# A change to a kernel

A Trainium2 kernel in Tile for eight cores. Each change is traced through the code before it is run; then its result is given, and at the end why.

## The inputs

From the reference program:

~~~python
kernel_name = 'mk_seq_postln_d1_jaxref_r8_73e5c8'
~~~

The reference program's inputs, by name, type and shape, before any split over the cores:

~~~text
L0_attn_x: bfloat16 [2, 1024, 256]
L0_attn_w_dkv: bfloat16 [256, 64]
L0_attn_w_kr: bfloat16 [256, 64]
L0_attn_w_uk: bfloat16 [64, 2048]
L0_attn_w_uv: bfloat16 [64, 2048]
L0_attn_w_dq: bfloat16 [256, 192]
L0_attn_w_qr: bfloat16 [192, 1024]
L0_attn_w_uq: bfloat16 [192, 2048]
L0_attn_w_o: bfloat16 [2048, 256]
L0_ffn_w1: bfloat16 [682, 256]
L0_ffn_w3: bfloat16 [682, 256]
L0_ffn_w2: bfloat16 [256, 682]
~~~

## The kernel

This version passes the check below. Lines that stand in the diff are not repeated here, as marked.

~~~python
import numpy as np
import ml_dtypes
from contextlib import ExitStack
import concourse.bass as bass
import concourse.tile as tile
from concourse import mybir
BF = mybir.dt.bfloat16
HF = mybir.dt.float16
F32 = mybir.dt.float32
ACT = mybir.ActivationFunctionType
ALU = mybir.AluOpType
AX = mybir.AxisListType
S = 1024
D = 256
TOK = 256
HID = 682
HS = 86
# ... lines 18 to 23 stand in the diff
        "L0_attn_x": ("core_a", None, None),
        "L0_attn_w_uq": (None, ALL8),
        "L0_attn_w_uk": (None, ALL8),
        "L0_attn_w_uv": (None, ALL8),
        "L0_attn_w_o": (ALL8, None),
        "L0_ffn_w2": (ALL8, None),
    }
def _tables():
    inv = 1.0 / 10000.0 ** (np.arange(0, 64, 2, dtype=np.float32) / 64.0)
    ang = np.arange(S, dtype=np.float32)[:, None] * inv[None, :].astype(np.float32)
    cc = np.repeat(np.cos(ang).T, 2, axis=0)
    ss = np.repeat(np.sin(ang).T, 2, axis=0)
    ss[0::2] *= -1.0
    full = np.stack([np.concatenate([cc, cc]), np.concatenate([ss, ss])], axis=1)
    keys = np.concatenate([full[0:64, :, 0:512], full[64:128, :, 512:1024]], axis=0)
    return np.ascontiguousarray(full).astype(np.float16), np.ascontiguousarray(keys).astype(np.float16)
def kernel(tc: tile.TileContext, ins: dict, outs: list) -> None:
    nc = tc.nc
    x = ins["L0_attn_x"]
    g = lambda n: ins["L0_attn_" + n]
    f = lambda n: ins["L0_ffn_" + n]
    out = outs[0]
    groups = [list(range(8))]
    full_np, keys_np = _tables()
    table = nc.inline_tensor(full_np, name="rope_tab")
    ktable = nc.inline_tensor(keys_np, name="rope_keys")
    eye_h = nc.inline_tensor(np.eye(128, dtype=np.float16), name="eye_h")
    eye_b = nc.inline_tensor(np.eye(128, dtype=ml_dtypes.bfloat16), name="eye_b")
    mk = np.ones((8, 128), np.float32)
    mk[7, 0:6] = 0.0
    mask_t = nc.inline_tensor(mk, name="mask_t")
# ... lines 55 to 63 stand in the diff
        eyeh = cp.tile([128, 128], HF, name="eyeh")
# ... lines 65 to 103 stand in the diff
        for i, n in enumerate(("w1", "w3")):
            nc.sync.dma_start(out=w13[:, i, :], in_=f(n)[bass.ds(hoff, HS), :])
# ... lines 106 to 136 stand in the diff
        def swap(dst, src, eng):
            d = dst.rearrange("p (i two) -> p i two", two=2)
            v = src.rearrange("p (i two) -> p i two", two=2)
            for b in range(2):
                eng.tensor_copy(d[:, :, b], v[:, :, 1 - b])
        wks = cp.tile([128, 2, 64], BF, name="wks")
# ... lines 143 to 236 stand in the diff
        part_all = cp.tile([128, 8, 3], F32, name="part_all")
# ... lines 238 to 297 stand in the diff
            st = wp.tile([128, 6], F32, name="st")
# ... lines 299 to 377 stand in the diff
~~~

## The check

Each version is built for the chip and then run in the instruction-level simulator with its race detector on. The run must end, and the outputs must be finite and agree with the reference within bounds. A version can fail by a data race, a semaphore race, a deadlock, NaN or inf, wrong values, a read of memory that it has not written, or a refusal by the build. The simulator fills memory that was never written with NaN and refuses most reads of bytes that still belong to an earlier tile. Tile gives a tile its slot at its first write; tiles of one tag take their slots in the order in which the code first writes them, while other ready work may be reordered; a deadlock over slots is found when the kernel is built.

## Change 1, to the kernel above

~~~diff
--- before.py
+++ after.py
@@ -18,6 +18,9 @@
 SHIFT = 60.0
 SCALE = float(1.0 / np.sqrt(np.float32(192.0)))
 EPS = 1e-5
+L_LO = float(np.exp(-60.0))
+L_HI = float(np.exp(80.0))
+BIAS = -SHIFT
 ALL8 = ("core_a", "core_b", "hbm")
 def input_shard_spec():
     return {
@@ -55,9 +58,8 @@
     with ExitStack() as es:
         cp = es.enter_context(tc.sbuf_pool(name="const", bufs=1))
         wp = es.enter_context(tc.sbuf_pool(name="work", bufs=2))
-        ppool = es.enter_context(tc.sbuf_pool(name="pt", bufs=4))
+        ppool = es.enter_context(tc.sbuf_pool(name="pt", bufs=5))
         psS = es.enter_context(tc.psum_pool(name="psS", bufs=2))
-        psA = es.enter_context(tc.psum_pool(name="psA", bufs=1))
         psB = es.enter_context(tc.psum_pool(name="psB", bufs=1))
         xb = [cp.tile([128, 4, 256], BF, name=f"xb{i}") for i in range(2)]
         eyeb = cp.tile([128, 128], BF, name="eyeb")
@@ -65,39 +67,34 @@
         wuqs = cp.tile([128, 2, 256], BF, name="wuqs")
         wuks = cp.tile([64, 256], BF, name="wuks")
         wk = cp.tile([128, 2, 192], BF, name="wk")
-        wdq = cp.tile([128, 2, 256], BF, name="wdq")
+        wdq = cp.tile([128, 2, 192], BF, name="wdq")
         kt = cp.tile([128, 2, 512], HF, name="kt")
         qt = cp.tile([128, 2, TOK], HF, name="qt")
         wqr = cp.tile([128, 1024], BF, name="wqr")
-        wqr2 = cp.tile([128, 1024], BF, name="wqr2")
-        wqr2r = cp.tile([128, 1024], BF, name="wqr2r")
+        wqr2 = cp.tile([64, 1024], BF, name="wqr2")
         wqrs = cp.tile([128, 1024], BF, name="wqrs")
+        wqr2s = cp.tile([64, 1024], BF, name="wqr2s")
         wuvs = cp.tile([64, 256], BF, name="wuvs")
         wos = cp.tile([128, 2, 256], BF, name="wos")
         w13 = cp.tile([HS, 2, 256], BF, name="w13")
         w2s = cp.tile([32, 688], BF, name="w2s")
         xo = cp.tile([128, 2, 256], BF, name="xo")
         mask = cp.tile([128, 1], F32, name="mask")
-        nc.sync.dma_start(out=xb[0][:], in_=x[0, 0:512].rearrange("(t p) d -> p t d", p=128))
-        nc.sync.dma_start(out=xb[1][:], in_=x[0, 512:1024].rearrange("(t p) d -> p t d", p=128))
-        nc.scalar.dma_start(out=eyeb[:], in_=eye_b[:, :])
-        nc.scalar.dma_start(out=wuqs[:, 0, :], in_=g("w_uq")[0:128, :])
-        nc.scalar.dma_start(out=wuqs[0:64, 1, :], in_=g("w_uq")[128:192, :])
-        nc.scalar.dma_start(out=wuqs[64:128, 1, :], in_=g("w_uq")[128:192, :])
-        nc.scalar.dma_start(out=wuks[:], in_=g("w_uk")[:, :])
+        nc.sync.dma_start(out=eyeb[:], in_=eye_b[:, :])
+        nc.scalar.dma_start(out=xb[0][:], in_=x[0, 0:512].rearrange("(t p) d -> p t d", p=128))
+        nc.sync.dma_start(out=wuqs[:, 0, :], in_=g("w_uq")[0:128, :])
+        nc.sync.dma_start(out=wuqs[0:64, 1, :], in_=g("w_uq")[128:192, :])
+        nc.sync.dma_start(out=wuks[:], in_=g("w_uk")[:, :])
+        nc.scalar.dma_start(out=xb[1][:], in_=x[0, 512:1024].rearrange("(t p) d -> p t d", p=128))
+        nc.scalar.dma_start(out=wdq[:], in_=g("w_dq").rearrange("(c p) n -> p c n", p=128))
+        nc.scalar.dma_start(out=wqr[:], in_=g("w_qr")[0:128, :])
         nc.sync.dma_start(out=wk[:, :, 0:64], in_=g("w_kr").rearrange("(c p) n -> p c n", p=128))
         nc.sync.dma_start(out=wk[:, :, 64:128], in_=g("w_dkv").rearrange("(c p) n -> p c n", p=128))
-        nc.scalar.dma_start(out=wdq[:, :, 0:192], in_=g("w_dq").rearrange("(c p) n -> p c n", p=128))
-        nc.sync.dma_start(out=wqr[:], in_=g("w_qr")[0:128, :])
         nc.sync.dma_start(out=kt[:], in_=ktable[:, :, :])
-        nc.sync.dma_start(out=wqr2[0:64, :], in_=g("w_qr")[128:192, :])
-        nc.sync.dma_start(out=wqr2r[64:128, :], in_=g("w_qr")[128:192, :])
         pid = nc.sync.partition_id()
         off = (pid % 4) * TOK
+        nc.sync.dma_start(out=wqr2[:], in_=g("w_qr")[128:192, :])
         nc.sync.dma_start(out=qt[:], in_=table[:, :, bass.ds(off, TOK)])
-        nc.sync.dma_start(out=eyeh[:], in_=eye_h[:, :])
-        nc.sync.dma_start(out=wuvs[:], in_=g("w_uv")[:, :])
-        nc.sync.dma_start(out=wos[:], in_=g("w_o").rearrange("(h p) n -> p h n", p=128))
         hoff = nc.s_assert_within(pid * HS - (pid // 7) * 6, 0, HID - HS,
                                   skip_runtime_bounds_check_because="pid <= 7, and pid // 7 takes the last slice back to HID - HS")
         nc.gpsimd.memset(w2s[:, 602:608], 0.0)
@@ -106,31 +103,50 @@
         nc.sync.dma_start(out=w2s[:, 0:602], in_=f("w2")[:, 0:602])
         nc.sync.dma_start(out=w2s[:, 608:688], in_=f("w2")[:, 602:682])
         nc.sync.dma_start(out=mask[:], in_=mask_t[bass.ds(pid, 1), :].rearrange("a p -> p a"))
+        nc.sync.dma_start(out=wuvs[:], in_=g("w_uv")[:, :])
+        nc.sync.dma_start(out=wos[:], in_=g("w_o").rearrange("(h p) n -> p h n", p=128))
+        nc.sync.dma_start(out=eyeh[:], in_=eye_h[:, :])
         nc.sync.dma_start(out=xo[:], in_=x[0, bass.ds(off, TOK), :].rearrange("(t p) d -> p t d", p=128))
         mhalf = cp.tile([128, 1], F32, name="mhalf")
         nc.gpsimd.memset(mhalf[:], -0.5)
         ones = cp.tile([128, 128], F32, name="ones")
         nc.gpsimd.memset(ones[:], 1.0)
-        nshift = cp.tile([128, 1], F32, name="nshift")
-        nc.gpsimd.memset(nshift[:], -SHIFT)
+        warm = cp.tile([128, 1], F32, name="warm")
+        nc.scalar.activation(warm[:], mhalf[:], ACT.Exp)
         pid_pe = nc.tensor.partition_id()
         off_pe = (pid_pe % 4) * TOK
+        es.enter_context(tc.manual_schedule(engines={mybir.EngineType.PE}))
+        def s_tile(dt=F32):
+            return psS.tile([128, 2, 512], dt, name="ps_s")
+        def bank(tag, shape, dt=F32):
+            return psB.tile(shape, dt, name="ps_" + tag)
         wqk_all = cp.tile([128, 8, 256], HF, name="wqk_all")
         wvo_all = cp.tile([128, 8, 256], HF, name="wvo_all")
         wqk_own = cp.tile([128, 256], HF, name="wqk_own")
-        tT = cp.tile([128, 640], BF, name="tT")
-        p = psA.tile([128, 640], BF, name="ps_a")
+        tT = cp.tile([128, 512], BF, name="tT")
+        xT = cp.tile([128, 2, S], BF, name="xT")
+        def x_t(n):
+            p = s_tile(BF)
+            for c in range(2):
+                for t in range(4):
+                    nc.tensor.transpose(p[:, c, t * 128:(t + 1) * 128], xb[n][:, t, c * 128:(c + 1) * 128], eyeb[:])
+            nc.vector.tensor_copy(xT[:, 0, n * 512:(n + 1) * 512], p[:, 0, :])
+            nc.scalar.copy(xT[:, 1, n * 512:(n + 1) * 512], p[:, 1, :])
+        p = bank("L", [128, 512], BF)
         for h in range(2):
-            for r in range(2):
-                nc.tensor.transpose(p[:, (h * 2 + r) * 128:(h * 2 + r + 1) * 128], wuqs[:, r, h * 128:(h + 1) * 128], eyeb[:])
-            nc.tensor.transpose(p[:, 512 + h * 64:576 + h * 64], wuks[:, h * 128:(h + 1) * 128], eyeb[0:64, 0:64])
+            nc.tensor.transpose(p[:, h * 192:h * 192 + 128], wuqs[:, 0, h * 128:(h + 1) * 128], eyeb[:])
+            nc.tensor.transpose(p[:, h * 192 + 128:h * 192 + 192], wuqs[0:64, 1, h * 128:(h + 1) * 128], eyeb[0:64, 0:64])
+            nc.tensor.transpose(p[:, 384 + h * 64:448 + h * 64], wuks[:, h * 128:(h + 1) * 128], eyeb[0:64, 0:64])
         nc.vector.tensor_copy(tT[:], p[:])
-        p = psB.tile([128, 2, 128], F32, name="ps_l")
-        for r in range(2):
-            for h in range(2):
-                nc.tensor.matmul(p[:, r, (1 - h) * 64:(2 - h) * 64], tT[:, (h * 2 + r) * 128:(h * 2 + r + 1) * 128],
-                                 tT[:, 512 + h * 64:576 + h * 64], start=True, stop=True)
-        nc.vector.tensor_copy(wqk_own[:], p[:].rearrange("p r n -> p (r n)"))
+        x_t(0)
+        p = bank("L", [128, 2, 128])
+        for h in range(2):
+            nc.tensor.matmul(p[:, 0, (1 - h) * 64:(2 - h) * 64], tT[:, h * 192:h * 192 + 128], tT[:, 384 + h * 64:448 + h * 64], start=True, stop=True)
+        for h in range(2):
+            nc.tensor.matmul(p[0:64, 1, (1 - h) * 64:(2 - h) * 64], tT[:, h * 192 + 128:h * 192 + 192], tT[:, 384 + h * 64:448 + h * 64], start=True, stop=True)
+        nc.gpsimd.memset(wqk_own[64:128, 128:256], 0.0)
+        nc.vector.tensor_copy(wqk_own[:, 0:128], p[:, 0, :])
+        nc.vector.tensor_copy(wqk_own[0:64, 128:256], p[0:64, 1, :])
         with tc.collective(replica_groups=groups, shared_outs=[wqk_all[:]], sems=1) as cc:
             inc = cc.remote_dma_broadcast_einops(wqk_all[:], wqk_own[:], remote_sem=cc.sems[0], repeat="R p f -> S p R f")
             cc.wait_inc(cc.sems[0], inc, acquire=[wqk_all[:]])
@@ -143,94 +159,114 @@
         for c in range(2):
             swap(wks[:, c, :], wk[:, c, 0:64], nc.gpsimd)
         nc.gpsimd.tensor_copy(wk[:, :, 128:192], wk[:, :, 64:128])
-        nc.gpsimd.tensor_copy(wdq[:, :, 192:256], wdq[:, :, 128:192])
         for hf in range(2):
             sl = slice(hf * 512, hf * 512 + 512)
             swap(wqrs[:, sl], wqr[:, sl], nc.gpsimd)
-            swap(wqr2[64:128, sl], wqr2r[64:128, sl], nc.gpsimd)
-        xT = cp.tile([128, 2, S], BF, name="xT")
-        for n in range(2):
-            p = psS.tile([128, 2, 512], BF, name="ps_s")
+            swap(wqr2s[:, sl], wqr2[:, sl], nc.gpsimd)
+        x_t(1)
+        cq = cp.tile([128, 2, TOK], HF, name="cq")
+        pc = bank("A", [128, 2, 256])
+        for m, mm in ((0, 128), (1, 64)):
             for c in range(2):
-                for t in range(4):
-                    nc.tensor.transpose(p[:, c, t * 128:(t + 1) * 128], xb[n][:, t, c * 128:(c + 1) * 128], eyeb[:])
-            nc.vector.tensor_copy(xT[:, 0, n * 512:(n + 1) * 512], p[:, 0, :])
-            nc.scalar.copy(xT[:, 1, n * 512:(n + 1) * 512], p[:, 1, :])
-        cq = cp.tile([128, 2, TOK], HF, name="cq")
-        pc = psA.tile([128, 2, 256], F32, name="ps_a")
-        for m in range(2):
-            for c in range(2):
-                nc.tensor.matmul(pc[:, m, :], wdq[:, c, m * 128:(m + 1) * 128], xT[:, c, bass.ds(off_pe, TOK)], start=c == 0, stop=c == 1)
-        nc.vector.tensor_copy(cq[:], pc[:])
+                nc.tensor.matmul(pc[0:mm, m, :], wdq[:, c, m * 128:m * 128 + mm], xT[:, c, bass.ds(off_pe, TOK)], start=c == 0, stop=c == 1)
+        nc.vector.tensor_copy(cq[:, 0, :], pc[:, 0, :])
+        nc.scalar.copy(cq[0:64, 1, :], pc[0:64, 1, :])
         kn = cp.tile([128, S], HF, name="kn")
         kf = cp.tile([128, S], HF, name="kf")
-        pk = psS.tile([128, 2, 512], F32, name="ps_s")
+        pk = s_tile()
         for i, wsrc in enumerate((wk, wks)):
             for c in range(2):
                 for n in range(2):
                     nc.tensor.matmul(pk[n * 64:n * 64 + 64, i, :], wsrc[:, c, 0:64], xT[:, c, n * 512:(n + 1) * 512], start=c == 0, stop=c == 1)
-        pl = psS.tile([128, 2, 512], F32, name="ps_s")
+        ta = wp.tile([128, 2, 512], HF, name="kta")
+        nc.vector.tensor_tensor(out=ta[:], in0=pk[:], in1=kt[:], op=ALU.mult)
+        pl = s_tile()
         for n in range(2):
             for c in range(2):
                 nc.tensor.matmul(pl[:, n, :], wk[:, c, 64:192], xT[:, c, n * 512:(n + 1) * 512], start=c == 0, stop=c == 1)
-        ta = wp.tile([128, 2, 512], HF, name="kta")
-        nc.vector.tensor_tensor(out=ta[:], in0=pk[:], in1=kt[:], op=ALU.mult)
         nc.scalar.copy(kn[64:128, :], pl[64:128].rearrange("p n k -> p (n k)"))
         nc.vector.tensor_tensor(out=kn[0:64, 0:512], in0=ta[0:64, 0], in1=ta[0:64, 1], op=ALU.add)
         nc.vector.tensor_tensor(out=kf[64:128, 512:1024], in0=ta[64:128, 0], in1=ta[64:128, 1], op=ALU.add)
+        nc.scalar.copy(kf[0:64, :], pl[0:64].rearrange("p n k -> p (n k)"))
         nc.vector.tensor_copy(kn[0:64, 512:1024], kf[64:128, 512:1024])
         nc.vector.tensor_copy(kf[64:128, 0:512], kn[0:64, 0:512])
-        nc.scalar.copy(kf[0:64, :], pl[0:64].rearrange("p n k -> p (n k)"))
         v1 = cp.tile([128, 8, 65], HF, name="v1")
         nc.gpsimd.memset(v1[:, :, 64:65], 1.0)
         def values():
-            pv = psB.tile([128, 8, 64], F32, name="ps_l")
+            pv = bank("O", [128, 8, 64])
             for t in range(8):
                 for c in range(2):
                     nc.tensor.matmul(pv[:, t, :], xT[:, c, t * 128:(t + 1) * 128], wk[:, c, 64:128], start=c == 0, stop=c == 1)
             nc.vector.tensor_copy(v1[:, :, 0:64], pv[:])
-        olat = cp.tile([128, 2, 16, 64], HF, name="olat")
-        lsum = cp.tile([128, 2, 16], F32, name="lsum")
-        qs = {}
-        def qprep(j):
-            ab = psA.tile([128, 2, 512], F32, name="ps_a")
+        qh = [cp.tile([128, 2, 2, 2, 128], HF, name=f"qh{m}") for m in range(4)]
+        def rope_q(j, early):
+            m, i = divmod(j, 2)
             sl = slice(j * 128, (j + 1) * 128)
-            nc.tensor.matmul(ab[:, 0, 0:256], wqr[:, sl], cq[:, 0, :], start=True, stop=False)
-            nc.tensor.matmul(ab[:, 1, 0:256], wqrs[:, sl], cq[:, 0, :], start=True, stop=False)
-            nc.tensor.matmul(ab[:, 0, 0:256], wqr2[0:64, sl], cq[0:64, 1, :], start=False, stop=True)
-            nc.tensor.matmul(ab[:, 1, 0:256], wqr2[64:128, sl], cq[64:128, 1, :], start=False, stop=True)
-            pq = psB.tile([128, 256], F32, name="ps_l")
+            if early:
+                ab = s_tile()[:, :, 0:256]
+            else:
+                ab = bank("A", [128, 2, 256])[:]
+            for k, (u, w) in enumerate(((wqr, wqr2), (wqrs, wqr2s))):
+                nc.tensor.matmul(ab[:, k, :], u[:, sl], cq[:, 0, :], start=True, stop=False)
+                nc.tensor.matmul(ab[:, k, :], w[:, sl], cq[0:64, 1, :], start=False, stop=True)
+            tq = wp.tile([128, 2, 256], HF, name="qta")
+            nc.vector.tensor_tensor(out=tq[:], in0=ab, in1=qt[:], op=ALU.mult)
+            for par in range(2):
+                r = slice(par * 64, par * 64 + 64)
+                t = tq[r].rearrange("p k (b q) -> p k b q", b=2)
+                eng = nc.vector if early else nc.gpsimd
+                eng.tensor_tensor(out=qh[m][r, :, par, i, :], in0=t[:, 0], in1=t[:, 1], op=ALU.add)
+        def lat_q(j):
+            m, i = divmod(j, 2)
+            pq = bank("L", [128, 2, 128])
             nc.tensor.matmul(pq[:], wqk_all[:, j, 0:128], cq[:, 0, :], start=True, stop=False)
             nc.tensor.matmul(pq[:], wqk_all[0:64, j, 128:256], cq[0:64, 1, :], start=False, stop=True)
-            tq = wp.tile([128, 2, 256], HF, name="qta")
-            nc.vector.tensor_tensor(out=tq[:], in0=ab[:, :, 0:256], in1=qt[:], op=ALU.mult)
-            q = cp.tile([128, 2, 256], HF, name=f"qh{j}")
-            nc.gpsimd.tensor_tensor(out=q[0:64, 0, :], in0=tq[0:64, 0, :], in1=tq[0:64, 1, :], op=ALU.add)
-            nc.gpsimd.tensor_tensor(out=q[64:128, 1, :], in0=tq[64:128, 0, :], in1=tq[64:128, 1, :], op=ALU.add)
-            nc.vector.tensor_copy(q[64:128, 0, :], pq[64:128, :])
-            nc.vector.tensor_copy(q[0:64, 1, :], pq[0:64, :])
-            qs[j] = q
-        pts = {}
-        def scores(h, b):
-            q = qs[h // 2]
-            k = kn if h % 2 == 0 else kf
-            pt = ppool.tile([128, 8, 128], BF, name="ptile")
-            ps = psS.tile([128, 8, 128], F32, name="ps_s")
-            for kb in range(8):
-                nc.tensor.matmul(ps[:, kb, :], k[:, kb * 128:(kb + 1) * 128], q[:, h % 2, b * 128:(b + 1) * 128], start=True, stop=True)
-            nc.scalar.activation(pt[:], ps[:], ACT.Exp, bias=nshift[:], scale=SCALE)
-            pts[h] = pt
-        def pvmm(j, b):
-            po = psB.tile([128, 2, 65], F32, name="ps_o")
+            nc.vector.tensor_copy(qh[m][64:128, :, 0, i, :], pq[64:128])
+            nc.vector.tensor_copy(qh[m][0:64, :, 1, i, :], pq[0:64])
+        olat = [[cp.tile([128, 2, 2, 64], HF, name=f"olat{b}{m}") for m in range(4)] for b in range(2)]
+        lsum = cp.tile([128, 2, 4, 2, 2], F32, name="lsum")
+        pts, pos, accs, oTs = {}, {}, {}, {}
+        def chunk(i):
+            return i // 16, (i // 4) % 4, (i // 2) % 2, i % 2
+        def scores(i):
+            b, m, par, kh = chunk(i)
+            k = kf if par else kn
+            ps = psS.tile([128, 4, 256], F32, name="ps_s")
+            for kb in range(4):
+                kk = (kh * 4 + kb) * 128
+                nc.tensor.matmul(ps[:, kb, :], k[:, kk:kk + 128], qh[m][:, b, par, :, :].rearrange("p i q -> p (i q)"), start=True, stop=True)
+            pt = ppool.tile([128, 4, 2, 128], BF, name="ptile")
+            nc.scalar.activation(pt[:].rearrange("p k i q -> p k (i q)"), ps[:], ACT.Exp, bias=BIAS, scale=SCALE)
+            pts[i] = pt
+        def normalize(po, b, m, par):
+            l = lsum[:, b, m, par, :]
+            nc.vector.tensor_copy(l, po[:, :, 64])
+            nc.vector.tensor_tensor(out=olat[b][m][:, :, par, :], in0=po[:, :, 0:64], in1=l.unsqueeze(2).to_broadcast([128, 2, 64]), op=ALU.divide)
+        def pv(i):
+            b, m, par, kh = chunk(i)
+            if kh == 0:
+                pos[0] = bank("O", [128, 2, 65])
+            po = pos[0]
+            pt = pts.pop(i)
+            for u in range(2):
+                for kb in range(4):
+                    nc.tensor.matmul(po[:, u, :], pt[:, kb, u, :], v1[:, kh * 4 + kb, :], start=kh == 0 and kb == 0, stop=kh == 1 and kb == 3)
+            if kh == 1:
+                normalize(po, b, m, par)
+        def o_t(b, m, tag):
+            p = bank(tag, [128, 2, 128], HF)
             for i in range(2):
-                pt = pts.pop(2 * j + i)
-                for kb in range(8):
-                    nc.tensor.matmul(po[:, i, :], pt[:, kb, :], v1[:, kb, :], start=kb == 0, stop=kb == 7)
-            nc.vector.tensor_copy(lsum[:, b, 2 * j:2 * j + 2], po[:, :, 64])
-            rc = wp.tile([128, 2], F32, name="rc")
-            nc.vector.reciprocal(rc[:], lsum[:, b, 2 * j:2 * j + 2])
-            nc.vector.tensor_tensor(out=olat[:, b, 2 * j:2 * j + 2, :], in0=po[:, :, 0:64],
-                                    in1=rc[:].unsqueeze(2).to_broadcast([128, 2, 64]), op=ALU.mult)
+                nc.tensor.transpose(p[:, i, :], olat[b][m][:, i].rearrange("p h l -> p (h l)"), eyeh[:])
+            oT = wp.tile([128, 2, 128], HF, name="oT")
+            nc.vector.tensor_copy(oT[:], p[:])
+            oTs[b, m] = oT
+        def proj(b, m):
+            if m == 0:
+                accs[b] = bank("C", [128, 256])
+                nc.tensor.matmul(accs[b][:], eyeb[:], xo[:, b, :], start=True, stop=False)
+            oT = oTs.pop((b, m))
+            for i in range(2):
+                nc.tensor.matmul(accs[b][:], oT[:, i, :], wvo_all[:, 2 * m + i, :], start=False, stop=m == 3 and i == 1)
         sc = cp.tile([128, 8], F32, name="sc")
         neg = cp.tile([128, 3], F32, name="neg")
         part = cp.tile([128, 3], F32, name="part")
@@ -238,60 +274,63 @@
         ffn_own = cp.tile([128, 536], BF, name="ffn_own")
         ffn_all = cp.tile([128, 8, 536], BF, name="ffn_all")
         w13T = cp.tile([128, 4, 688], BF, name="w13T")
-        def prep_wvo():
-            wuvT = cp.tile([128, 128], BF, name="wuvT")
-            p = psB.tile([128, 128], BF, name="ps_o")
+        wuvT = cp.tile([128, 128], BF, name="wuvT")
+        wvo_own = cp.tile([128, 256], HF, name="wvo_own")
+        q13 = cp.tile([HS, 2, 256], BF, name="q13")
+        q2 = cp.tile([32, 688], BF, name="q2")
+        def gather(dst, src):
+            with tc.collective(replica_groups=groups, shared_outs=[dst[:]], sems=1) as cc:
+                inc = cc.remote_dma_broadcast_einops(dst[:], src[:], remote_sem=cc.sems[0], repeat="R p f -> S p R f")
+                cc.wait_inc(cc.sems[0], inc, acquire=[dst[:]])
+        def abs_sums():
+            nc.gpsimd.memset(part[:], 0.0)
+            ab = wp.tile([128, 688], BF, name="abscr")
+            for i in range(2):
+                nc.scalar.activation(ab[0:HS, 0:256], w13[:, i, :], ACT.Abs, accum_out=part[0:HS, i:i + 1])
+            nc.scalar.activation(ab[0:32, :], w2s[:], ACT.Abs, accum_out=part[0:32, 2:3])
+            nc.vector.tensor_scalar(out=part[:, 0:2], in0=part[:, 0:2], scalar1=mask[:, 0:1], scalar2=None, op0=ALU.mult)
+            gather(part_all, part)
+        def wvo_a():
+            p = bank("L", [128, 128], BF)
             for h in range(2):
                 nc.tensor.transpose(p[:, h * 64:h * 64 + 64], wuvs[:, h * 128:(h + 1) * 128], eyeb[0:64, 0:64])
             nc.vector.tensor_copy(wuvT[:], p[:])
-            p = psB.tile([128, 256], F32, name="ps_o")
+        def wvo_b():
+            p = bank("L", [128, 256])
             for h in range(2):
                 nc.tensor.matmul(p[h * 64:h * 64 + 64, :], wuvT[:, h * 64:h * 64 + 64], wos[:, h, :], start=True, stop=True)
-            wvo_own = cp.tile([128, 256], HF, name="wvo_own")
             nc.vector.tensor_copy(wvo_own[:], p[:])
-            nc.gpsimd.memset(part[:], 0.0)
-            with nc.allow_low_precision(reason="fp32 sums"):
-                for i in range(2):
-                    nc.vector.tensor_reduce(part[0:HS, i:i + 1], w13[:, i, :], axis=AX.X, op=ALU.add, apply_absolute_value=True)
-                nc.vector.tensor_reduce(part[0:32, 2:3], w2s[:], axis=AX.X, op=ALU.add, apply_absolute_value=True)
-            nc.vector.tensor_scalar(out=part[:, 0:2], in0=part[:, 0:2], scalar1=mask[:, 0:1], scalar2=None, op0=ALU.mult)
-            with tc.collective(replica_groups=groups, shared_outs=[wvo_all[:], part_all[:]], sems=1) as cc:
-                inc = cc.remote_dma_broadcast_einops(wvo_all[:], wvo_own[:], remote_sem=cc.sems[0], repeat="R p f -> S p R f")
-                inc += cc.remote_dma_broadcast_einops(part_all[:], part[:], remote_sem=cc.sems[0], repeat="R p f -> S p R f")
-                cc.wait_inc(cc.sems[0], inc, acquire=[wvo_all[:], part_all[:]])
-        def prep_ffn():
+            gather(wvo_all, wvo_own)
+        def scales():
             tot = wp.tile([128, 3], F32, name="tot")
             nc.vector.tensor_reduce(tot[:], part_all[:].rearrange("p r k -> p k r"), axis=AX.X, op=ALU.add)
-            p3 = psB.tile([128, 3], F32, name="ps_o")
+            p3 = bank("L", [128, 3])
             nc.tensor.matmul(p3[:], ones[:], tot[:], start=True, stop=True)
             nc.vector.tensor_scalar(out=sc[:, 0:3], in0=p3[:], scalar1=1.0 / (HID * D), scalar2=None, op0=ALU.mult)
             nc.vector.tensor_scalar(out=sc[:, 3:6], in0=sc[:, 0:3], scalar1=0.5, scalar2=None, op0=ALU.mult)
             nc.vector.tensor_scalar(out=neg[:], in0=sc[:, 0:3], scalar1=-0.5, scalar2=None, op0=ALU.mult)
             nc.vector.tensor_tensor(out=sc[:, 6:7], in0=sc[:, 0:1], in1=sc[:, 1:2], op=ALU.mult)
             nc.vector.tensor_tensor(out=sc[:, 6:7], in0=sc[:, 6:7], in1=sc[:, 5:6], op=ALU.mult)
-            q13 = cp.tile([HS, 2, 256], BF, name="q13")
-            q2 = cp.tile([32, 688], BF, name="q2")
             for i, (src, dst, n) in enumerate(((w13[:, 0, :], q13[:, 0, :], HS), (w13[:, 1, :], q13[:, 1, :], HS), (w2s[:], q2[:], 32))):
                 lo = wp.tile([128, 688], BF, name="lo")
                 m = src.shape[1]
                 nc.vector.tensor_scalar(out=lo[0:n, 0:m], in0=src, scalar1=neg[0:n, i:i + 1], scalar2=None, op0=ALU.is_lt)
-                nc.vector.tensor_scalar(out=dst, in0=src, scalar1=sc[0:n, 3 + i:4 + i], scalar2=None, op0=ALU.is_gt)
-                nc.vector.tensor_tensor(out=dst, in0=dst, in1=lo[0:n, 0:m], op=ALU.subtract)
-            p = psB.tile([128, 4, HS], BF, name="ps_o")
+                nc.vector.scalar_tensor_tensor(out=dst, in0=src, scalar=sc[0:n, 3 + i:4 + i], in1=lo[0:n, 0:m], op0=ALU.is_gt, op1=ALU.subtract)
+        def ffn_a():
+            p = bank("L", [128, 4, HS], BF)
             for i in range(2):
                 for c in range(2):
                     nc.tensor.transpose(p[:, c * 2 + i, :], q13[:, i, c * 128:(c + 1) * 128], eyeb[0:HS, 0:HS])
             nc.vector.tensor_copy(ffn_own[:, 0:344], p[:].rearrange("p a b -> p (a b)"))
-            p = psB.tile([128, 6, 32], BF, name="ps_o")
+        def ffn_b():
+            p = bank("L", [128, 6, 32], BF)
             for k in range(6):
                 m = min(128, 688 - k * 128)
                 nc.tensor.transpose(p[0:m, k, :], q2[:, k * 128:k * 128 + m], eyeb[0:32, 0:32])
             nc.gpsimd.memset(ffn_own[:, 504:536], 0.0)
             nc.vector.tensor_copy(ffn_own[:, 344:504], p[:, 0:5, :].rearrange("p a b -> p (a b)"))
             nc.vector.tensor_copy(ffn_own[0:48, 504:536], p[0:48, 5, :])
-            with tc.collective(replica_groups=groups, shared_outs=[ffn_all[:]], sems=1) as cc:
-                inc = cc.remote_dma_broadcast_einops(ffn_all[:], ffn_own[:], remote_sem=cc.sems[0], repeat="R p f -> S p R f")
-                cc.wait_inc(cc.sems[0], inc, acquire=[ffn_all[:]])
+            gather(ffn_all, ffn_own)
             for a in range(4):
                 nc.gpsimd.tensor_copy(w13T[:, a, :].rearrange("p (r h) -> p r h", r=8), ffn_all[:, :, a * HS:(a + 1) * HS])
         def layernorm(dst, src):
@@ -299,79 +338,90 @@
             mv = wp.tile([128, 2], F32, name="mv")
             nc.vector.bn_stats(st[:], src)
             nc.vector.bn_aggr(mv[:], st[:])
-            ve = wp.tile([128, 1], F32, name="ve")
-            nc.vector.tensor_scalar(out=ve[:], in0=mv[:, 1:2], scalar1=EPS, scalar2=None, op0=ALU.add)
             rs = wp.tile([128, 1], F32, name="rs")
-            nc.gpsimd.tensor_tensor(out=rs[:], in0=ve[:], in1=mhalf[:, 0:1], op=ALU.pow)
+            nc.gpsimd.scalar_tensor_tensor(out=rs[:], in0=mv[:, 1:2], scalar=EPS, in1=mhalf[:, 0:1], op0=ALU.add, op1=ALU.pow)
             nc.vector.tensor_scalar(out=dst, in0=src, scalar1=mv[:, 0:1], scalar2=rs[:], op0=ALU.subtract, op1=ALU.mult)
-        every = [cp.tile([128, 8, 256], BF, name=f"every{b}") for b in range(2)]
-        def tail(b):
-            oT = wp.tile([128, 8, 128], HF, name="oT")
-            p = psA.tile([128, 8, 128], HF, name="ps_a")
-            for j in range(8):
-                nc.tensor.transpose(p[:, j, :], olat[:, b, 2 * j:2 * j + 2, :].rearrange("p h l -> p (h l)"), eyeh[:])
-            nc.vector.tensor_copy(oT[:], p[:])
-            p = psA.tile([128, 256], F32, name="ps_a")
-            for j in range(8):
-                nc.tensor.matmul(p[:], oT[:, j, :], wvo_all[:, j, :], start=j == 0, stop=j == 7)
-            xa = wp.tile([128, 256], F32, name="xa")
-            nc.vector.tensor_tensor(out=xa[:], in0=p[:], in1=xo[:, b, :], op=ALU.add)
-            x1 = wp.tile([128, 256], F32, name="x1")
-            layernorm(x1[:], xa[:])
+        every = [cp.tile([128, 8, 256], BF, name="every0"), cp.tile([128, 8, 264], BF, name="every1")]
+        y = [cp.tile([128, 256], BF, name="y0"), cp.tile([128, 264], BF, name="y1")]
+        st8 = {}
+        def t_norm(b):
             x1h = wp.tile([128, 256], HF, name="x1h")
-            nc.vector.tensor_copy(x1h[:], x1[:])
+            layernorm(x1h[:], accs[b][:])
+            st8[b, "x1h"] = x1h
+        def t_tr(b):
             x1T = wp.tile([128, 2, 128], HF, name="x1T")
-            p = psB.tile([128, 2, 128], HF, name="ps_l")
+            p = bank("L", [128, 2, 128], HF)
             for c in range(2):
-                nc.tensor.transpose(p[:, c, :], x1h[:, c * 128:(c + 1) * 128], eyeh[:])
+                nc.tensor.transpose(p[:, c, :], st8[b, "x1h"][:, c * 128:(c + 1) * 128], eyeh[:])
             nc.vector.tensor_copy(x1T[:], p[:])
-            gT = wp.tile([128, 6, 128], BF, name="gT")
-            th = wp.tile([128, 6, 128], F32, name="th")
-            for half in range(2):
-                p = psA.tile([128, 2, 512], F32, name="ps_a")
-                for kk in range(3):
-                    k = half * 3 + kk
-                    m = min(128, 688 - k * 128)
-                    for i in range(2):
-                        for c in range(2):
-                            nc.tensor.matmul(p[0:m, i, kk * 128:(kk + 1) * 128], w13T[:, c * 2 + i, k * 128:k * 128 + m], x1T[:, c, :], start=c == 0, stop=c == 1)
-                for (lo, hi, m) in ((0, 3, 128),) if half == 0 else ((0, 2, 128), (2, 3, 48)):
-                    hs = slice(half * 3 + lo, half * 3 + hi)
-                    h1 = p[0:m, 0, lo * 128:hi * 128].rearrange("p (k t) -> p k t", t=128)
-                    h3 = p[0:m, 1, lo * 128:hi * 128].rearrange("p (k t) -> p k t", t=128)
-                    nc.scalar.activation(th[0:m, hs, :], h1, ACT.Tanh, scale=sc[0:m, 3:4])
-                    nc.vector.scalar_tensor_tensor(out=th[0:m, hs, :], in0=th[0:m, hs, :], scalar=1.0, in1=h1, op0=ALU.add, op1=ALU.mult)
-                    nc.vector.tensor_tensor(out=gT[0:m, hs, :], in0=th[0:m, hs, :], in1=h3, op=ALU.mult)
-            p = psB.tile([128, 256], F32, name="ps_l")
+            st8[b, "x1T"] = x1T
+            st8[b, "gT"] = wp.tile([128, 6, 128], BF, name="gT")
+        def t_up(b, n, wide):
+            x1T, gT = st8[b, "x1T"], st8[b, "gT"]
+            p = s_tile()[:, :, 0:256] if wide else bank("A", [128, 2, 256])[:]
+            for kk in range(2):
+                k = n * 2 + kk
+                m = min(128, 688 - k * 128)
+                for i in range(2):
+                    for c in range(2):
+                        nc.tensor.matmul(p[0:m, i, kk * 128:(kk + 1) * 128], w13T[:, c * 2 + i, k * 128:k * 128 + m], x1T[:, c, :], start=c == 0, stop=c == 1)
+            th = wp.tile([128, 2, 128], F32, name="th")
+            for (lo, hi, m) in ((0, 2, 128),) if n < 2 else ((0, 1, 128), (1, 2, 48)):
+                h1 = p[0:m, 0, lo * 128:hi * 128].rearrange("p (k t) -> p k t", t=128)
+                h3 = p[0:m, 1, lo * 128:hi * 128].rearrange("p (k t) -> p k t", t=128)
+                nc.scalar.activation(th[0:m, lo:hi, :], h1, ACT.Tanh, scale=sc[0:m, 3:4])
+                nc.vector.scalar_tensor_tensor(out=th[0:m, lo:hi, :], in0=th[0:m, lo:hi, :], scalar=1.0, in1=h1, op0=ALU.add, op1=ALU.mult)
+                nc.vector.scalar_tensor_tensor(out=gT[0:m, 2 * n + lo:2 * n + hi, :], in0=th[0:m, lo:hi, :], scalar=sc[0:m, 6:7], in1=h3, op0=ALU.mult, op1=ALU.mult)
+        def t_down(b):
+            gT = st8[b, "gT"]
+            p = bank("L", [128, 256])
+            nc.tensor.matmul(p[:], eyeh[:], st8[b, "x1h"][:], start=True, stop=False)
             for k in range(6):
                 m = min(128, 688 - k * 128)
-                nc.tensor.matmul(p[:], gT[0:m, k, :], ffn_all[0:m, :, 344 + k * 32:376 + k * 32], start=k == 0, stop=k == 5)
-            xa = wp.tile([128, 256], F32, name="xa")
-            nc.vector.scalar_tensor_tensor(out=xa[:], in0=p[:], scalar=sc[:, 6:7], in1=x1[:], op0=ALU.mult, op1=ALU.add)
-            y = cp.tile([128, 256], BF, name=f"y{b}")
-            layernorm(y[:], xa[:])
-            with tc.collective(replica_groups=groups, shared_outs=[every[b][:]], sems=1) as cc:
-                inc = cc.remote_dma_broadcast_einops(every[b][:], y[:], remote_sem=cc.sems[0], repeat="R p f -> S p R f")
-                cc.wait_inc(cc.sems[0], inc, acquire=[every[b][:]])
-            nc.sync.dma_start(out=out[:, :, :].flatten_outer_dims().rearrange("(r b p) n -> b p r n", r=8, b=2)[b], in_=every[b][:])
-        qprep(0)
+                nc.tensor.matmul(p[:], gT[0:m, k, :], ffn_all[0:m, :, 344 + k * 32:376 + k * 32], start=False, stop=k == 5)
+            layernorm(y[b][:, 0:256], p[:])
+        def flags():
+            ok = wp.tile([128, 16, 2], F32, name="ok")
+            l = lsum[:].rearrange("p b m h i -> p (b m h i)")
+            o = ok[:].rearrange("p a b -> p (a b)")
+            nc.vector.tensor_scalar(out=o, in0=l, scalar1=L_LO, scalar2=None, op0=ALU.is_ge)
+            nc.vector.scalar_tensor_tensor(out=o, in0=l, scalar=L_HI, in1=o, op0=ALU.is_le, op1=ALU.mult)
+            with nc.allow_low_precision(reason="0 or 1"):
+                nc.vector.tensor_reduce(y[1][:, 256:257], o, axis=AX.X, op=ALU.min)
+        def send(b):
+            gather(every[b], y[b])
+            nc.sync.dma_start(out=out[:, :, :].flatten_outer_dims().rearrange("(r b p) n -> b p r n", r=8, b=2)[b], in_=every[b][:, :, 0:256])
+        rope_q(0, True)
         values()
-        for j in range(8):
-            scores(2 * j, 0)
-            if j + 1 < 8:
-                qprep(j + 1)
-            scores(2 * j + 1, 0)
-            if j > 0:
-                pvmm(j - 1, 0)
-            if j == 2:
-                prep_wvo()
-            if j == 4:
-                prep_ffn()
-        for j in range(8):
-            scores(2 * j, 1)
-            scores(2 * j + 1, 1)
-            pvmm((j - 1) % 8, 0 if j == 0 else 1)
-            if j == 1:
-                tail(0)
-        pvmm(7, 1)
-        tail(1)
+        rope_q(1, True)
+        rope_q(2, True)
+        rope_q(3, True)
+        for j in range(4):
+            lat_q(j)
+        scores(0)
+        scores(1)
+        abs_sums()
+        fill = {
+            0: [(rope_q, 4, False)], 1: [(lat_q, 4)], 2: [(rope_q, 5, False)], 3: [(lat_q, 5), (wvo_a,)],
+            4: [(rope_q, 6, False)], 5: [(lat_q, 6), (wvo_b,)], 6: [(rope_q, 7, False)], 7: [(lat_q, 7)],
+            8: [(scales,)], 9: [(o_t, 0, 0, "A")], 10: [(ffn_a,)], 11: [(o_t, 0, 1, "A"), (ffn_b,)], 12: [(proj, 0, 0)],
+            13: [(o_t, 0, 2, "A"), (proj, 0, 1)], 15: [(proj, 0, 2)],
+            17: [(o_t, 0, 3, "A")], 18: [(proj, 0, 3), (t_norm, 0)], 20: [(o_t, 1, 0, "A")], 21: [(t_tr, 0)],
+            22: [(t_up, 0, 0, False)], 23: [(proj, 1, 0)], 24: [(t_up, 0, 1, False), (o_t, 1, 1, "L")],
+            25: [(proj, 1, 1)], 26: [(t_up, 0, 2, False)], 28: [(t_down, 0)], 29: [(o_t, 1, 2, "A"), (send, 0)], 30: [(proj, 1, 2)],
+        }
+        for i in range(32):
+            if i + 2 < 32:
+                scores(i + 2)
+            for fn, *a in fill.get(i, ()):
+                fn(*a)
+            pv(i)
+        o_t(1, 3, "A")
+        proj(1, 3)
+        t_norm(1)
+        t_tr(1)
+        for n in range(3):
+            t_up(1, n, True)
+        flags()
+        t_down(1)
+        send(1)
~~~

### Trace

1. The diff in order.
   - Constants `L_LO`, `L_HI`, `BIAS`.
   - Pools: `pt` to 5 buffers; `psA` gone.
   - Loads: `wdq` cut to 192 columns, `wqr2` to 64 rows, new `wqr2s`, reordered DMAs, `nshift` replaced by an immediate, `warm` added.
   - PE under `manual_schedule`; helpers `s_tile` and `bank`.
   - `tT` is 512 wide; `wqk_own` is written in three pieces.
   - `cq`, keys, `values`.
   - Queries in `qh[m]`, 32 score chunks, `normalize`, `o_t`/`proj`.
   - `abs_sums`, `wvo_a`/`wvo_b`, `scales`, `ffn_a`/`ffn_b`, `gather`.
   - Layernorm with a GpSimd pow, tail pieces, `y1` and `every1` at 264 columns, `flags`, `send`, and the `fill` table.

2. PSUM space. `ps_s` holds at most [128,2,512] F32 or [128,4,256] F32, 4 KiB, two banks, times two buffers: four banks. `psB` has tags L, A, O and C, each at most 2 KiB (`values` is 8*64*4 = 2048 bytes): four banks. That makes 8 of 8, so it fits exactly.

3. Do the cut weights leave a reader of unwritten bytes? `wuqs[64:128, 1, :]` is no longer loaded; the only reader of slot 1 is `wuqs[0:64, 1, ...]`. `wdq` is read at 0:128 and 128:192, both loaded. `wqr2` and `wqr2s` are [64,1024]; `swap` fills both parities of both halves. `tT` gets 0:192 and 192:384 from the two heads, then 384:512. `wqk_own[64:128, 128:256]` gets the memset and the two copies cover the rest before the broadcast of the whole tile. Here the sender fills its padding explicitly.

4. Do accumulation groups clear one another? In `pc`, m=0 runs c=0 and 1 before m=1 starts in the same bank. In `rope_q` on bank A, k=0 starts and stops before k=1 starts; in the early form the two k's lie in different banks. `pv` runs u=0 for kb 0..3 with kh=0, then u=1 for kh=0, and only at kh=1 continues u=0. The start of u=1 comes while u=0 is open, in the same bank and quadrants. The Trainium skill's PSUM page says a `first_mm` clears the bits over the whole 2 KiB bank on the written quadrants, so a later matmul without it overwrites.

5. Follow that with numbers. `po` is [128,2,65] F32, 520 bytes, one bank, rows 0..127. Chunk 0 (kh=0): u=0, kb=0 has start=True and sets bits on columns 0..64; kb 1..3 add. Then u=1, kb=0 has `start=kh == 0 and kb == 0` True: all bits of the bank are cleared and only columns 65..129 are set. kb 1..3 add there. Chunk 1 (kh=1): u=0, kb=0 has start False, with the bits of columns 0..64 clear: it overwrites the kh=0 partial sum. Then kb 1..3 add. u=1 accumulates properly.

6. Is anything between that restores the bits? Bank O is used only by `values` and `pv`, and PE runs in code order; between `pv(0)` and `pv(1)` come matmuls in other banks. Nothing sets columns 0..64 of O. So `po[:, 0, :]` holds only keys 512..1023, both in numerator and in column 64. Head i=0 of each pair attends to half the keys: finite, normalized, but wrong. The old `pvmm` finished all eight kb of i=0 before starting i=1, so it did not have this. The stated simulator follows the written bits of PSUM. It recurs for every (b, m, par), 16 times.

7. Slots under fixed PE order. `pt`: scores run two ahead, at most three live of five. `oT`: `o_t(0,2)` at 13 takes the slot freed by `proj(0,0)` at 12; `o_t(1,1)` at 24 takes that of `proj(0,3)` at 18. Bank C: `proj(1,0)` at 23 follows `t_norm(0)` at 18. The slot order has no cycle.

8. Are query and latent tiles ready? `scores(8)` runs at i=6; `lat_q(5)` ran at 3. `scores(12)` runs at i=10; `lat_q(7)` ran at 7. `rope_q` and `lat_q` together write both row halves for both parities. `o_t(0,0)` at 9 follows `pv(3)`; `o_t(1,2)` at 29 follows `pv(27)`.

9. Bank sharing between engines: `x_t` and `cq` have VectorE and ScalarE reading one bank; Tile serializes same-bank pairs within a tensor. `normalize`, `rope_q` and `t_up` each take one PSUM tensor input, which VectorE permits. GpSimd operands are all SBUF.

10. Padding of `y1`. It is [128,264]; `layernorm` writes 0:256 and `flags` writes 256:257. `gather(every[b], y[b])` reads `src[:]`, all 264. Who writes 257:264? No printed line does. This is a read of never-written bytes at the last send. They land in `every1` columns that the output DMA, `every[b][:, :, 0:256]`, does not read, so NaN would not reach the output; the read itself counts only if the simulator refuses it on a DMA.

11. Weighing. Two faults stand. The cleared partial sum is certain on every schedule and alters half the heads. The unwritten seven columns of `y1` are read during the run, at `send(1)`, before any comparison, and the check names a read of memory not written as a failure. If that read is tolerated, the values are still wrong. The printed text says never-written memory is filled with NaN and that refusal applies to bytes of an earlier tile; `y1` sits in a bufs=1 pool, so a plain copy of fill may go through. The certain fault is the numerical one, so the forecast is finite outputs that differ from the reference, with the unwritten read as the nearest alternative.

Verdict before the run: it gives wrong values (chance of passing: 4 in 100).

### Result

The version was refused by the build.

~~~text
ValueError: I-836: Engine Pool is invalid for TensorScalarPtr instruction. Must be DVE. A scalar_tensor_tensor runs only on the Vector engine (DVE), and the compiler refuses the program. Use nc.vector.scalar_tensor_tensor
~~~

## Trying a fix

The message says that a scalar_tensor_tensor was put on Pool and only DVE runs it. The change set this off in `layernorm`, where it fused the EPS add and the pow into `nc.gpsimd.scalar_tensor_tensor`. The other printed calls of that name are on `nc.vector`. The repair needs the two operations apart: the add on VectorE, then the two-tensor pow on GpSimd, the form that the passing kernel ran. Moving the fused call to VectorE would rest on a pow there that nothing printed shows. Two faults behind the refusal are mended too: the cleared sum of steps 4 to 6, by finishing all eight key blocks of one `u` before the next, and the unwritten `y1` columns of step 10, by a memset.

~~~diff
--- before.py
+++ after.py
@@ -246,12 +246,11 @@
             b, m, par, kh = chunk(i)
             if kh == 0:
-                pos[0] = bank("O", [128, 2, 65])
-            po = pos[0]
-            pt = pts.pop(i)
+                return
+            po = bank("O", [128, 2, 65])
+            pair = (pts.pop(i - 1), pts.pop(i))
             for u in range(2):
-                for kb in range(4):
-                    nc.tensor.matmul(po[:, u, :], pt[:, kb, u, :], v1[:, kh * 4 + kb, :], start=kh == 0 and kb == 0, stop=kh == 1 and kb == 3)
-            if kh == 1:
-                normalize(po, b, m, par)
+                for kb in range(8):
+                    nc.tensor.matmul(po[:, u, :], pair[kb // 4][:, kb % 4, u, :], v1[:, kb, :], start=kb == 0, stop=kb == 7)
+            normalize(po, b, m, par)
         def o_t(b, m, tag):
             p = bank(tag, [128, 2, 128], HF)
@@ -340,5 +339,7 @@
             nc.vector.bn_aggr(mv[:], st[:])
             rs = wp.tile([128, 1], F32, name="rs")
-            nc.gpsimd.scalar_tensor_tensor(out=rs[:], in0=mv[:, 1:2], scalar=EPS, in1=mhalf[:, 0:1], op0=ALU.add, op1=ALU.pow)
+            ve = wp.tile([128, 1], F32, name="ve")
+            nc.vector.tensor_scalar(out=ve[:], in0=mv[:, 1:2], scalar1=EPS, scalar2=None, op0=ALU.add)
+            nc.gpsimd.tensor_tensor(out=rs[:], in0=ve[:], in1=mhalf[:, 0:1], op=ALU.pow)
             nc.vector.tensor_scalar(out=dst, in0=src, scalar1=mv[:, 0:1], scalar2=rs[:], op0=ALU.subtract, op1=ALU.mult)
         every = [cp.tile([128, 8, 256], BF, name="every0"), cp.tile([128, 8, 264], BF, name="every1")]
@@ -382,4 +383,5 @@
             layernorm(y[b][:, 0:256], p[:])
         def flags():
+            nc.gpsimd.memset(y[1][:, 256:264], 0.0)
             ok = wp.tile([128, 16, 2], F32, name="ok")
             l = lsum[:].rearrange("p b m h i -> p (b m h i)")
~~~

Pool now gets only the tensor_tensor pow that it ran before. Each sum in bank O ends before the next start clears the bits. Holding the even chunk until the odd one raises the live `ptile` buffers to four of five, so no slot cycle arises; `ve` adds a few bytes. The memset precedes the flag in column 256 and is ordered by Tile. What remains is a fault in the rest of the large rewrite, such as a race at a gather. Chance of passing: 72 in 100.

The patched version stopped with an error in the simulator.

~~~text
concourse.bass_interp.WorkerFailure: Worker process crashed during simulation: 1 (exit code 1), 2 (exit code 1), 3 (exit code 1), 4 (exit code 1), 5 (exit code 1), 6 (exit code 1), 7 (exit code 1), 8 (exit code 1)
Worker 1 raised NotImplementedError: DVE TensorTensor wait:S[DVE_88]>=37 out=[dt.float16@olat00_264_set:[[256, 128], [128, 2], [1, 64]]] in=[dt.float32@ps_O_414_set:[[130, 128], [65, 2], [1, 64]], dt.float32@lsum_272_set:[[32, 128], [1, 2], [0, 64]]] op=AluOpType.divide  update:S[DVE_88]++1 layer=timed_kernel: divide has no VectorE implementation on trn2 (neuron-cc rejects it); use GpSimd
(The other workers' errors are in this exception's `raised`, and on stderr.)
~~~

### A second try, on top of the first

The first fault is gone: the build accepted the patched version, and the simulator ran until another fault, which the refusal had hidden, showed. All eight workers crashed; the printed error is worker 1's. A DVE TensorTensor with op divide has no VectorE implementation on trn2. Its output `olat00`, its inputs `ps_O` with step 65 over 2 and `lsum` with step 0 over 64 name the last line of `normalize`, which the change wrote in place of reciprocal and mult. The message points to GpSimd, but the numerator is in PSUM, which GpSimd cannot reach. The repair therefore takes the reciprocal of `l` into an SBUF tile and multiplies on VectorE, as the old `pvmm` did. No other printed line uses `ALU.divide`; `lsum` stays raw for `flags`.

~~~diff
--- before.py
+++ after.py
@@ -242,5 +242,7 @@
             l = lsum[:, b, m, par, :]
             nc.vector.tensor_copy(l, po[:, :, 64])
-            nc.vector.tensor_tensor(out=olat[b][m][:, :, par, :], in0=po[:, :, 0:64], in1=l.unsqueeze(2).to_broadcast([128, 2, 64]), op=ALU.divide)
+            rc = wp.tile([128, 2], F32, name="rc")
+            nc.vector.reciprocal(rc[:], l)
+            nc.vector.tensor_tensor(out=olat[b][m][:, :, par, :], in0=po[:, :, 0:64], in1=rc[:].unsqueeze(2).to_broadcast([128, 2, 64]), op=ALU.mult)
         def pv(i):
             b, m, par, kh = chunk(i)
~~~

The reciprocal and the mult are the pair that the passing kernel ran on VectorE with the same shapes, one input in PSUM and one in SBUF. `rc` costs 32 bytes a partition, with padding, in each of two buffers, and its reader directly follows its writer, so it adds no slot wait. The run stopped at the first normalize, so the projections, the tail, `flags` and the later gathers have not been simulated. A fault hidden there is the main risk. Chance of passing: 76 in 100.

The patched version passed the check.

The pass confirms the split `pow` and the reciprocal with mult; the patched version was not run on a chip. No run tested the `pv` reorder or the `y1` memset alone, so no run shows that either was needed; for the reorder the need rests on the PSUM rule of step 4. The patch cures both reported faults. It gives up the even chunk's early matmuls: they now wait for the odd chunk. A `start` that also needs `u == 0`, with a `stop` that also needs `u == 1`, might keep them. `pos` is left unused.

## Why change 1 failed

Two rules decide the case, and both come from the messages. A `scalar_tensor_tensor` runs only on the Vector engine. Before the change a Vector `tensor_scalar` and a GpSimd `tensor_tensor` with `ALU.pow` did this work, so no such instruction reached Pool.

The first run showed a second fault: VectorE has no `ALU.divide` for two tensors on trn2. The message points to GpSimd, but the Trainium skill's page on PSUM says that GpSimd cannot reach that memory, where `po` lies. Before the change `pvmm` took `nc.vector.reciprocal` and multiplied, which avoided the divide.

On a chip. The build refuses this version, so no program exists and nothing reaches a chip.

The trace in hindsight. Step 9 fell short. Its "GpSimd operands are all SBUF" and its count of one PSUM input for `normalize` check where operands lie, but never whether the engine may run the instruction or its operation. Step 1 had listed "Layernorm with a GpSimd pow", yet no later step quoted that line or the `ALU.divide` of `normalize`. In both places the diff replaced an accepted form by a new one, and that was the place to stop. Step 11 then ranked only wrong values and an unwritten read, though a build refusal comes before either.

Steps 4 to 6 found two interleaved groups in one bank, and step 10 found the unwritten columns 257 to 263 of `y1`. The patched version removes both, but no run shows what either would have done alone.

To carry over. When a change fuses two instructions into one or swaps the operation, check that the engine it names may run that instruction with that operation, and not only that its operands lie in a memory that engine reaches; here a `scalar_tensor_tensor` on GpSimd was refused by the build, and a divide on VectorE stopped the simulator.
